# A change to a kernel

A Trainium2 kernel in raw Bass. Each change is traced through the code before it is run; then its result is given, and at the end why.

## The inputs

The reference program's inputs, by name, type and shape:

~~~text
x: float32 [4, 1024, 256]
ctx_2048: float32 [4, 64, 512]
L0_attn_w_qkva: float32 [256, 768]
L0_attn_gamma: float32 [256]
L0_xattn_Wq: float32 [256, 1024]
L0_xattn_Wkv: float32 [512, 2048]
L0_xattn_null_kv: float32 [2, 64]
L0_xattn_Wout: float32 [1024, 256]
L0_xattn_ln_scale: float32 [256]
L0_xattn_ln_bias: float32 [256]
L0_ffn_w_gate: float32 [1024, 256]
L0_ffn_w_up: float32 [1024, 256]
L0_ffn_w_down: float32 [256, 1024]
~~~

## The kernel

This version passes the check below. Parts that the changes do not touch are left out, as marked.

~~~python
from contextlib import ExitStack
import concourse.bass as bass
from concourse import mybir
F32 = mybir.dt.float32
F32R = mybir.dt.float32r
BF16 = mybir.dt.bfloat16
ALU = mybir.AluOpType
ACT = mybir.ActivationFunctionType
AX = mybir.AxisListType
P = 128
MAGIC = 12582912.0
QMAX = 127.0
CLIP = 1e-5
def decoder_layer(nc, x, ctx_in, w_qkva, gamma, Wq, Wkv, null_kv, Wout, ln_scale, ln_bias,
                  w_gate, w_up, w_down, out):
    B, N, D = x.shape
    MK, CTX = ctx_in.shape[1:]
    INNER = Wq.shape[1]
    DH = null_kv.shape[1]
    H = INNER // DH
    FI = w_gate.shape[0]
    T = B * N // P
    TB = N // P
    KD = D // P
    GT = 4
    GN = GT * P
    NG = T // GT
    HC = INNER // P
    J = MK + 1
    BANKS_S = 4
    HB = H // BANKS_S
    CC = CTX // P
    FC = FI // P
    BM = B * MK
    assert (KD, GT, DH, MK, H, N // GN) == (2, 4, 64, 64, 16, 2) and BM == 256 and HB * J <= 512
    x_t = x.rearrange("b n d -> (b n) d").rearrange("(t p) d -> p t d", p=P)
    out_t = out.rearrange("b n d -> (b n) d").rearrange("(t p) d -> p t d", p=P)
    with ExitStack() as stack:
        def sbuf(name, shape, dt=F32):
            return stack.enter_context(nc.sbuf_tensor(name, shape, dt))
        def sem(name):
            return stack.enter_context(nc.semaphore(name))
        psum = stack.enter_context(nc.psum_tensor("psum", [P, 8, 512], F32))
        def bank(b, n=512):
            return psum[:, b, 0:n]
        def banks(b, n):
            return psum[:, b:b + n, :]
        xs = sbuf("xs", [P, T, D])
        VW = sbuf("VW", [P, B, HC, D])
        NP = 5 * H
# ... lines 51 to 54 left out
        wdT = sbuf("wdT", [P, FC, D], BF16)
        ident = sbuf("ident", [P, P])
        ident16 = sbuf("ident16", [P, P], BF16)
        ones = sbuf("ones", [P, P])
        expo = sbuf("expo", [P, 2 * GT])
        wscale = sbuf("wscale", [P, 3])
# ... lines 61 to 90 left out
        qs = sbuf("qs", [P, 2, 2])
        qr = sbuf("qr", [P, 2, 2])
        zw = sbuf("zw", [P, 2, 2])
        hw = sbuf("hw", [P, 2])
        with ExitStack() as early:
            region_w = early.enter_context(nc.sbuf_tensor("region_w", [P, KD * B * H * J], F32))
            region_a = early.enter_context(nc.sbuf_tensor("region_a", [P, GT * D + 4 * KD * GN], F32))
            w1hi = early.enter_context(nc.sbuf_tensor("w1hi", [P, KD, 3 * D], F32R))
            w1lo = early.enter_context(nc.sbuf_tensor("w1lo", [P, KD, 3 * D], F32R))
            xT1hi = early.enter_context(nc.sbuf_tensor("xT1hi", [P, 2, KD, GN], F32R))
            xT1lo = early.enter_context(nc.sbuf_tensor("xT1lo", [P, 2, KD, GN], F32R))
            region_b = early.enter_context(nc.sbuf_tensor("region_b", [P, 2048 + 9216], F32))
# ... lines 103 to 108 left out
        def carve(region, spec):
            views, at = {}, 0
            for name, n in spec:
                views[name] = region[:, at:at + n]
                at += n
            assert at <= region.shape[1], (at, region.shape)
            return views
        GD = GT * D
        a = carve(region_a, [("xn", GD), ("hid", 2 * KD * GN), ("y", 2 * KD * GN)])
        hid = a["hid"].rearrange("p (r k n) -> p r k n", r=2, k=KD)
        y1 = a["y"].rearrange("p (r k n) -> p r k n", r=2, k=KD)
        w1 = a["y"][:, 0:KD * 3 * D].rearrange("p (k n) -> p k n", k=KD)
        c = carve(region_c, [("sg", FI), ("h", FI), ("n", 2 * D // 2),
                             ("nvsel", HC * NP)])
        nvsel = c["nvsel"]
        sg3 = c["sg"]
        n3 = c["n"].bitcast(BF16).rearrange("p (r d) -> p r d", r=2)
# ... lines 126 to 139 left out
        WN = FI * D // P
# ... lines 141 to 150 left out
        pT = s["pT"].rearrange("p (c n) -> p c n", c=HC)
        y2 = s["y"].rearrange("p (r d) -> p r d", r=2)
        z3 = s["z"].rearrange("p (r d) -> p r d", r=2)
        nT3 = s["nT"].bitcast(BF16).rearrange("p (r k n) -> p r k n", r=2, k=KD)
        nh3 = s["nh"].bitcast(BF16)
        h3 = [c["h"], s["e"][:, 0:FI]]
        nhT3 = s["nhT"].bitcast(BF16).rearrange("p (k n) -> p k n", k=FC)
        x_loaded = [sem(f"x_loaded{i}") for i in range(4)]
        w1_loaded = sem("w1_loaded")
        gcol_loaded = sem("gcol_loaded")
        consts_set = sem("consts_set")
# ... lines 162 to 215 left out
        xT2_lo_ready = sem("xT2_lo_ready")
# ... lines 217 to 242 left out
        pT1_psum = sem("pT1_psum")
# ... lines 244 to 246 left out
        pT0_ready = sem("pT0_ready")
        pT1_ready = sem("pT1_ready")
        out_psum = sem("out_psum")
# ... lines 250 to 268 left out
        zw_done = sem("zw_done")
        zq_done = sem("zq_done")
        n3_ready = sem("n3_ready")
        nT_psum = sem("nT_psum")
        nT_ready = sem("nT_ready")
        gate_psum = sem("gate_psum")
        up_psum = sem("up_psum")
        silu_ready = sem("silu_ready")
        h_ready = sem("h_ready")
        hmax_done = sem("hmax_done")
        hq_done = sem("hq_done")
        nh_ready = sem("nh_ready")
        nhT_psum = sem("nhT_psum")
        nhT_ready = sem("nhT_ready")
        down_psum = sem("down_psum")
        x3_done = sem("x3_done")
        stored = sem("stored")
        def positive(value):
            return not isinstance(value, int) or value > 0
        def registers(eng, *values):
            return [value if isinstance(value, int) else eng.to_reg(value) for value in values]
        def tiles(eng, step, first, lo, hi, last, unroll):
            for n in range(first, lo):
                step(n, n % unroll)
            with eng.Fori(lo // unroll, hi // unroll) as i:
                for u in range(unroll):
                    step(unroll * i + u, u)
            for n in range(hi, last):
                step(n, n % unroll)
        def exists(n, count):
            return not isinstance(n, int) or 0 <= n < count
        def upto(n, count):
            return min(n, count) if isinstance(n, int) else n
        def filling(n):
            return isinstance(n, int) and n < 1
        def late(n):
            return isinstance(n, int) and n >= T
        def hidden(n):
            return h3[1 if isinstance(n, int) and n >= T - 5 and (n - (T - 5)) % 2 == 0 else 0]
        def half(n):
            return n >> 1
        def batch(n):
            b = n >> (TB.bit_length() - 1)
            return b if isinstance(b, int) else b.with_bounds(min_val=0, max_val=B - 1)
        S1 = (-2, 2, NG - 2, NG + 1, 2)
        S23 = (-2, 8, T - 4, T + 6, 4)
        block = stack.enter_context(nc.Block())
        @block.sync
        def _(sp):
            sp.dma_start(xs[:, GT * 0:GT * 1, :], x_t[:, GT * 0:GT * 1, :]).then_inc(x_loaded[0], 16)
            sp.dma_start(w1, w_qkva.rearrange("(k p) n -> p k n", p=P)) \
                .then_inc(w1_loaded, 16)
            sp.dma_start(gcol[:, :], gamma.rearrange("(k p) -> p k", p=P),
                 allow_slow_non_contiguous=True) \
                .then_inc(gcol_loaded, 16)
            sp.dma_start(xs[:, GT * 1:GT * 2, :], x_t[:, GT * 1:GT * 2, :]).then_inc(x_loaded[1], 16)
            sp.dma_start(xs[:, GT * 2:GT * 3, :], x_t[:, GT * 2:GT * 3, :]).then_inc(x_loaded[2], 16)
            sp.dma_start(raw[0].rearrange("p (j d) -> p j d", d=D), w_gate.rearrange("(j p) d -> p j d", p=P)) \
                .then_inc(ffn_loaded[0], 16)
            sp.dma_start(raw[1].rearrange("p (j d) -> p j d", d=D), w_up.rearrange("(j p) d -> p j d", p=P)) \
                .then_inc(ffn_loaded[1], 16)
            sp.dma_start(xs[:, GT * 3:, :], x_t[:, GT * 3:, :]).then_inc(x_loaded[3], 16)
            sp.dma_start(raw[2].rearrange("p (j f) -> p j f", f=FI), w_down.rearrange("(j p) f -> p j f", p=P)) \
                .then_inc(ffn_loaded[2], 16)
            sp.dma_start(ctx_raw, ctx_in.rearrange("b m c -> (b m) c").rearrange("(r p) c -> p r c", p=P)) \
                .then_inc(ctx_loaded, 16)
            sp.dma_start(wq_raw, Wq.rearrange("(k p) n -> p k n", p=P)) \
                .then_inc(wq_loaded, 16)
            sp.dma_start(wk, Wkv[:, 0:INNER].rearrange("(k p) n -> p k n", p=P)) \
                .then_inc(wk_loaded, 16)
            sp.dma_start(nk_bc[:, :], null_kv[0:1, :].broadcast_to([P, DH])) \
                .then_inc(null_loaded, 16)
            sp.dma_start(nv[0:DH, :], null_kv[1].rearrange("(d o) -> d o", o=1)) \
                .then_inc(null_loaded, 16)
            sp.dma_start(nv[DH:P, :], null_kv[1].rearrange("(d o) -> d o", o=1)) \
                .then_inc(null_loaded, 16)
            sp.dma_start(wv, Wkv[:, INNER:2 * INNER].rearrange("(k p) n -> p k n", p=P)) \
                .then_inc(wv_loaded, 16)
            sp.dma_start(wout, Wout.rearrange("(c p) n -> p c n", p=P)) \
                .then_inc(wout_loaded, 16)
            sp.dma_start(ls_bc[:, :], ln_scale.rearrange("(o d) -> o d", o=1).broadcast_to([P, D])) \
                .then_inc(ln_loaded, 16)
            sp.dma_start(lb_bc[:, :], ln_bias.rearrange("(o d) -> o d", o=1).broadcast_to([P, D])) \
                .then_inc(ln_loaded, 16)
            with sp.Fori(0, T) as t:
                sp.wait_ge(x3_done, t + 1)
                sp.dma_start(out_t[:, t, :], xs[:, t, :]).then_inc(stored, 16)
            sp.wait_ge(stored, 16 * T)
        @block.gpsimd
        def _(pool):
            pool.memset(expo[:, 0:GT], -0.5).then_inc(consts_set, 1)
            pool.memset(expo[:, GT:2 * GT], 0.5).then_inc(consts_set, 1)
            pool.memset(ident[:, :], 0.0).then_inc(ident_set, 1)
            pool.memset(ident16[:, :], 0.0).then_inc(ident_set, 1)
            pool.wait_ge(ident_set, 2)
            for t in (ident, ident16):
# ... lines 365 to 369 left out
            def rounded(i):
                pool.wait_ge(wrecip_done, 1)
                pool.tensor_scalar(raw[i], raw[i], wrecip[:, i:i + 1], MAGIC, ALU.mult, ALU.add) \
                    .then_inc(magic_added, 1)
                pool.wait_ge(magic_added, i + 1)
                pool.tensor_scalar(raw[i], raw[i], 1.0, -MAGIC, ALU.mult, ALU.add).then_inc(round_done, 1)
# ... lines 376 to 392 left out
            def stages2_3(n, u4):
# ... lines 394 to 411 left out
                                       e[:, :, MK].unsqueeze(1).broadcast_to([P, NP // H, H]),
                                       rden[:, v, :].unsqueeze(1).broadcast_to([P, NP // H, H]), ALU.mult) \
                        .then_inc(p_ready, 1)
                if exists(n - 2, T):
                    count, free = registers(pool, n - 1, n - 3)
                    pool.wait_ge(consts_set, 2)
                    pool.wait_ge(mv4_done, count)
                    if positive(free):
                        pool.wait_ge(z_ready, free)
                    pool.tensor_scalar(sc4[:, u, 0:1], mv4[:, u, 1:2], 1e-5, None, ALU.add).then_inc(ve4_done, 1)
                    pool.wait_ge(ve4_done, n - 1)
                    pool.tensor_tensor(sc4[:, u, 1:2], sc4[:, u, 0:1], expo[:, 0:1], ALU.pow).then_inc(rstd4_done, 1)
# ... lines 424 to 440 left out
                if exists(n - 3, T):
                    count, = registers(pool, n - 2)
                    pool.wait_ge(consts_set, 2)
                    pool.wait_ge(qr_done, count)
                    pool.tensor_scalar(z3[:, v, :], z3[:, v, :], qr[:, v, 1:2], MAGIC, ALU.mult, ALU.add) \
                        .then_inc(zq_done, 1)
                    count, free = registers(pool, n - 2, n - 4)
                    pool.wait_ge(consts_set, 2)
                    pool.wait_ge(zq_done, count)
                    if positive(free):
                        pool.wait_ge(nT_psum, free)
                    pool.tensor_scalar(n3[:, v, :], z3[:, v, :], MAGIC, QMAX, ALU.subtract, ALU.min) \
                        .then_inc(n3_ready, 1)
            tiles(pool, stages2_3, *S23)
        @block.scalar
        def _(act):
            act.preload_act_table(ACT.Sigmoid)
# ... lines 458 to 498 left out
            def put_bd_upper(i):
                act.wait_ge(fT_psum, i + 1)
                act.wait_ge(bd_zero, 1)
                if positive(i - 1):
                    act.wait_ge(fold_psum, i - 1)
                act.activation(bd[0:DH, i % 2, :, 0, :],
                               psum[0:DH, i % 2, 0:BM].rearrange("p (b j) -> p b j", b=B), ACT.Copy) \
                    .then_inc(bd_upper, 1)
            def put_fold_odd(i):
                act.wait_ge(fold_psum, i + 1)
                pair = i % HC
                src = bank(3 + 2 * (i % 2))
                if i < HC:
                    dst = Mhi[:, 1, :, 2 * pair * J:(2 * pair + 2) * J].rearrange("p b (h j) -> p b h j", h=2)
                    act.activation(dst[:, :, :, 0:MK], src.rearrange("p (b h j) -> p b h j", b=B, h=2),
                                   ACT.Copy).then_inc(fold_odd, 1)
                else:
                    act.activation(VW[:, 2:4, pair, :], src.rearrange("p (b n) -> p b n", b=2), ACT.Copy) \
                        .then_inc(fold_odd, 1)
            def norm2(n, slot):
                act.activation(xn2[:, slot, :], xs[:, n, :], ACT.Identity, bias=nmr2[:, bass.ds(n, 1)],
                               scale=rstd2[:, bass.ds(n, 1)]).then_inc(xn2_ready, 1)
            def norm2_pair(q, r):
                if positive(q - 1):
                    act.wait_ge(xT2_psum, q - 1)
                norm2(2 * q, 2 * r)
                norm2(2 * q + 1, 2 * r + 1)
            def xT2_pair(q, r):
                act.wait_ge(xT2_psum, q + 1)
                if positive(4 * q - 4):
                    act.wait_ge(sim_psum, 4 * q - 4)
                act.activation(xT2hi[:, r, :, :], bank(6).rearrange("p (k n) -> p k n", k=KD), ACT.Copy) \
                    .then_inc(xT2_ready, 1)
            def norm_out(n, v):
                act.wait_ge(nmr3_done, n)
                if positive(n - 2):
                    act.wait_ge(x2_done, n - 2)
                act.activation(y2[:, v, :], bank(7, D), ACT.Identity, bias=sc3[:, v, 2:3],
                               scale=sc3[:, v, 1:2]).then_inc(y2_ready, 1)
            def silu_gate(n, v):
                act.wait_ge(gate_psum, n - 4)
                act.wait_ge(zw_done, n - 4)
                if positive(n - 5):
                    act.wait_ge(h_ready, n - 5)
                act.activation(sg3, banks(0, 2).rearrange("p b n -> p (b n)"), ACT.Silu,
                               scale=zw[:, v, 0:1]).then_inc(silu_ready, 1)
            def norm3(n, v):
                act.wait_ge(nmr4_done, n - 2)
                if positive(n - 4):
                    act.wait_ge(n3_ready, n - 4)
                act.activation(z3[:, v, :], xs[:, n - 3, :], ACT.Identity, bias=sc4[:, v, 2:3],
                               scale=sc4[:, v, 1:2]).then_inc(z_ready, 1)
            def input_T(n, u):
                act.wait_ge(nT_psum, n - 3)
                if positive(n - 5):
                    act.wait_ge(up_psum, n - 5)
                act.activation(nT3[:, u, :, :].rearrange("p k n -> p (k n)"), bank(6).bitcast(BF16)[:, 0:D],
                               ACT.Copy).then_inc(nT_ready, 1)
            put_bd_upper(0)
            for i in range(2 * HC):
                if i + 1 < 2 * HC:
                    put_bd_upper(i + 1)
                put_fold_odd(i)
                if i == HC + 1:
                    act.wait_ge(vwn_psum, 1)
                    act.activation(VWnull[:, :], psum[0:NP, 7, 0:D], ACT.Copy).then_inc(vwn_hi, 1)
                    act.wait_ge(nmr2_done, NG)
                if i in (HC + 1, HC + 4):
# ... lines 567 to 571 left out
            def stages2_3(n, u4):
                u, v = u4 % 2, 1 - u4 % 2
                even = u4 % 2 == 0 and exists(n, T - 4)
                if not late(n) and exists(n - 1, T):
                    norm_out(n, v)
                if not late(n) and exists(n - 3, T):
                    norm3(n, v)
                if exists(n, T):
                    act.wait_ge(pT0_psum, n + 1)
                    if positive(n):
                        act.wait_ge(out_psum, n)
                    act.activation(pT[:, 0:HC // 2, :], bank(4).rearrange("p (c n) -> p c n", n=P), ACT.Copy) \
                        .then_inc(pT0_ready, 1)
                    act.wait_ge(pTn_psum, n + 1)
                    act.activation(pTn[:, :], psum[0:NP, 7, D:D + P], ACT.Copy).then_inc(pTn_hi, 1)
                if late(n) and exists(n - 5, T):
                    silu_gate(n, v)
                if exists(n - 6, T):
                    act.wait_ge(qr_done, n - 3)
                    act.activation(hidden(n - 6), hidden(n - 6), ACT.Identity, bias=MAGIC, scale=qr[:, u, 0:1]) \
                        .then_inc(hq_done, 1)
                if not late(n) and exists(n - 5, T):
                    silu_gate(n, v)
                if even:
                    act.wait_ge(xT2_psum, half(n) + 1)
                    norm2(n + 4, 2 * (u4 // 2))
                    norm2(n + 5, 2 * (u4 // 2) + 1)
                if late(n) and exists(n - 1, T):
                    norm_out(n, v)
                if late(n) and exists(n - 3, T):
                    norm3(n, v)
                if late(n) and exists(n - 4, T):
                    input_T(n, u)
                if exists(n - 6, T):
                    act.wait_ge(nhT_psum, n - 5)
                    if positive(n - 6):
                        act.wait_ge(down_psum, n - 6)
                    act.activation(nhT3.rearrange("p k n -> p (k n)"), bank(4).bitcast(BF16), ACT.Copy) \
                        .then_inc(nhT_ready, 1)
                if not late(n) and exists(n - 4, T):
                    input_T(n, u)
                if even:
                    xT2_pair(half(n) + 2, u4 // 2)
                if exists(n + 2, T):
                    act.wait_ge(sim_sub, 2 * (n + 2) + 2)
                    act.activation(e2[:, u, :], e2[:, u, :], ACT.Exp).then_inc(exp_done, 1)
            tiles(act, stages2_3, *S23)
        @block.vector
        def _(dve):
            def absum_of(i):
                dve.wait_ge(ffn_loaded[i], 16)
                dve.tensor_reduce(absum[:, i:i + 1], raw[i], AX.X, ALU.add, apply_absolute_value=True) \
                    .then_inc(absum_done, 1)
            def ternary(i):
                dve.wait_ge(round_done, i + 1)
                dve.tensor_scalar(tern[i], raw[i], 1.0, -1.0, ALU.min, ALU.max).then_inc(tern_ready, 1)
            def xT1_lesser(g, slot):
                dve.wait_ge(xT1_hi, g + 1)
                dve.tensor_tensor(xT1lo[:, slot, :, :], banks(0, 2), xT1hi[:, slot, :, :].bitcast(F32),
                                  ALU.subtract).then_inc(xT1_ready, 1)
# ... lines 632 to 754 left out
            def null_values():
                dve.wait_ge(nvsel_zero, 1)
                for pair in range(HC):
                    for j in range(2):
                        rows = slice(j * DH, (j + 1) * DH)
                        column = nvsel[rows, :].rearrange("p (c m h) -> p c m h", c=HC, h=H)[:, pair, 0::2, 2 * pair + j]
                        dve.tensor_copy(column, nv[rows, :].broadcast_to([DH, 3])).then_inc(nv_set, 1)
            def put_bd_lower(i):
                dve.wait_ge(fT_psum, i + 1)
                dve.wait_ge(bd_zero, 1)
                if positive(i - 1):
                    dve.wait_ge(fold_psum, i - 1)
                dve.tensor_copy(bd[DH:P, i % 2, :, 1, :],
                                psum[DH:P, i % 2, 0:BM].rearrange("p (b j) -> p b j", b=B)) \
                    .then_inc(bd_lower, 1)
# ... lines 770 to 785 left out
            def xT2_lesser(q, r):
                dve.wait_ge(xT2_ready, q + 1)
                dve.tensor_tensor(xT2lo[:, r, :, :], bank(6).rearrange("p (k n) -> p k n", k=KD), xT2hi[:, r, :, :].bitcast(F32),
                                  ALU.subtract).then_inc(xT2_lo_ready, 1)
# ... lines 790 to 804 left out
            def softmax_half(n, hh, u):
                scores = banks(2 * hh, 2)[:, :, 0:HB * J].rearrange("p b (h j) -> p b h j", j=J)
                dve.wait_ge(sim_psum, 2 * n + hh + 1)
                if hh == 0:
                    if positive(2 * n - 2):
                        dve.wait_ge(p_ready, 2 * n - 2)
                dve.tensor_reduce(mx[:, hh, :].rearrange("p (b h) -> p b h", h=HB), scores, AX.X, ALU.max) \
                    .then_inc(max_done, 1)
                dve.wait_ge(max_done, 2 * n + hh + 1)
                dve.tensor_tensor(
                    e2[:, u, hh * 2 * HB * J:(hh + 1) * 2 * HB * J].rearrange("p (b h j) -> p b h j", b=2, j=J),
                    scores,
                    mx[:, hh, :].rearrange("p (b h) -> p b h", h=HB).unsqueeze(3).broadcast_to([P, 2, HB, J]),
                    ALU.subtract).then_inc(sim_sub, 1)
            def exp_sum(n, slot):
                dve.wait_ge(exp_done, n + 1)
                dve.tensor_reduce(den[:, :], e2[:, slot, :].rearrange("p (h j) -> p h j", j=J), AX.X, ALU.add) \
                    .then_inc(den_done, 1)
            def exp_sum_reciprocal(n, slot):
                dve.wait_ge(den_done, n + 1)
                dve.reciprocal(rden[:, slot, :], den[:, :]).then_inc(rden_done, 1)
            def hidden_layer(n, v):
                dve.wait_ge(up_psum, n - 4)
                dve.wait_ge(zw_done, n - 4)
                dve.wait_ge(silu_ready, n - 4)
                if late(n):
                    dve.wait_ge(nh_ready, n - 6)
                    dve.wait_ge(p_ready, 2 * T)
                elif positive(n - 5):
                    dve.wait_ge(nh_ready, n - 5)
                dve.scalar_tensor_tensor(out=hidden(n - 5), in0=banks(2, 2).rearrange("p b n -> p (b n)"),
                                         scalar=zw[:, v, 1:2], in1=sg3, op0=ALU.mult, op1=ALU.mult) \
                    .then_inc(h_ready, 1)
            def residual(n, slot):
                dve.wait_ge(hw_done, n + 1)
                dve.wait_ge(down_psum, n + 1)
                dve.scalar_tensor_tensor(out=xs[:, n, :], in0=bank(5, D), scalar=hw[:, slot:slot + 1],
                                         in1=xs[:, n, :], op0=ALU.mult, op1=ALU.add) \
                    .then_inc(x3_done, 1)
            def stages2_3(n, u4):
                u, v = u4 % 2, 1 - u4 % 2
# ... lines 846 to 855 left out
                if exists(n, T):
                    dve.wait_ge(pTn_hi, n + 1)
                    lo = pTn[2 * H:3 * H, :]
                    dve.tensor_tensor(lo, psum[2 * H:3 * H, 7, D:D + P], lo.bitcast(F32), ALU.subtract) \
                        .then_inc(pTn_ready, 1)
                    dve.wait_ge(pT1_psum, n + 1)
                    if positive(n):
                        dve.wait_ge(out_psum, n)
                    dve.tensor_copy(pT[:, HC // 2:HC, :], bank(5).rearrange("p (c n) -> p c n", n=P)) \
                        .then_inc(pT1_ready, 1)
                if filling(n):
                    softmax_half(n + 2, 1, u)
                if late(n) and exists(n - 5, T):
                    hidden_layer(n, v)
                if exists(n - 6, T):
                    dve.wait_ge(hq_done, n - 5)
                    if positive(n - 6):
                        dve.wait_ge(nhT_psum, n - 6)
                    dve.tensor_scalar(nh3, hidden(n - 6), MAGIC, QMAX, ALU.subtract, ALU.min) \
                        .then_inc(nh_ready, 1)
                if late(n):
                    residual(n - 7, v)
                if not head and exists(n + 1, T):
                    exp_sum(n + 1, v)
                if exists(n - 2, T):
                    count, free = registers(dve, n - 1, n - 3)
                    dve.wait_ge(consts_set, 2)
                    dve.wait_ge(x2_done, count)
                    if positive(free):
                        dve.wait_ge(nmr4_done, free)
                    dve.bn_stats(st4[:, u, :], xs[:, n - 2, :]).then_inc(st4_done, 1)
                if not head and exists(n + 1, T):
# ... lines 888 to 913 left out
                if exists(n - 3, T) or exists(n - 5, T):
# ... lines 915 to 920 left out
                    dve.wait_ge(qs_done, n - 2)
                    dve.reciprocal(qr[:, v, both], qs[:, v, both]).then_inc(qr_done, 1)
                if exists(n - 3, T):
                    dve.tensor_scalar(zw[:, v, :], wscale[:, 0:2], qs[:, v, 1:2], None, ALU.mult) \
                        .then_inc(zw_done, 1)
                if exists(n - 5, T):
                    dve.tensor_scalar(hw[:, v:v + 1], qs[:, v, 0:1], wscale[:, 2:3], None, ALU.mult) \
                        .then_inc(hw_done, 1)
                if exists(n - 6, T) and not (isinstance(n, int) and T - 1 <= n < T + 5):
                    residual(n - 6, u)
            tiles(dve, stages2_3, *S23)
        @block.tensor
        def _(pe):
            def group(dst, terms):
                for i, (lhsT, rhs) in enumerate(terms):
                    mm = pe.matmul(dst, lhsT, rhs, start=i == 0, stop=i == len(terms) - 1)
                return mm
# ... lines 938 to 941 left out
                def project(part, k, b):
                    at = part * D + k * P
                    terms = [(w[:, kk, at:at + P], xT[:, u, kk, :])
                             for w, xT in ((w1hi, xT1hi), (w1lo, xT1hi), (w1hi, xT1lo)) for kk in range(KD)]
                    for i, (lhsT, rhs) in enumerate(terms):
                        if i == 2 * KD:
                            pe.wait_ge(xT1_ready, g + 1)
                        mm = pe.matmul(bank(b), lhsT, rhs, start=i == 0, stop=i == len(terms) - 1)
                    return mm
# ... lines 951 to 999 left out
            def weight_T(i):
                pe.wait_ge(tern_ready, i + 1)
                outer, inner = (FI // P, KD) if i < 2 else (KD, FC)
                for k in range(inner):
                    for o in range(outer):
                        at = (k * outer + o) * P
                        dst = bank(2 + 2 * i + at // 1024).bitcast(BF16)[:, at % 1024:at % 1024 + P]
                        mm = pe.transpose(dst, tern[i][:, (o * inner + k) * P:(o * inner + k + 1) * P], ident16[:, :])
                mm.then_inc(wT_psum, 1)
            def wq_T(part):
                for c_ in range(part * HC // 2, (part + 1) * HC // 2):
                    for k in range(KD):
                        mm = pe.transpose(psum[:, 2 + c_ // 2, (c_ % 2) * D + k * P:(c_ % 2) * D + (k + 1) * P],
                                          wq_raw[:, k, c_ * P:(c_ + 1) * P], ident[:, :])
                mm.then_inc(wqT_psum, 1)
            def kv_T(i):
                pe.wait_ge(ctxT_ready, 1)
                pe.wait_ge(wk_loaded if i < HC else wv_loaded, 16)
                if positive(i - 1):
                    pe.wait_ge(bd_upper, i - 1)
                if positive(i - 1):
                    pe.wait_ge(bd_lower, i - 1)
                w, pair = (wk if i < HC else wv), i % HC
                group(bank(i % 2, BM), [(w[:, k, pair * P:(pair + 1) * P], ctxT[:, k, :]) for k in range(CC)]) \
                    .then_inc(fT_psum, 1)
# ... lines 1025 to 1046 left out
            def pair_T(q, r):
                pe.wait_ge(xn2_ready, 2 * q + 2)
                if positive(q):
                    pe.wait_ge(xT2_lo_ready, q)
                for k in range(KD):
                    for t in range(2):
                        mm = pe.transpose(psum[:, 6, k * 2 * P + t * P:k * 2 * P + (t + 1) * P],
                                          xn2[:, 2 * r + t, k * P:(k + 1) * P], ident[:, :])
                mm.then_inc(xT2_psum, 1)
# ... lines 1056 to 1079 left out
            def scores_half(n, hh, u4, q, b):
                pe.wait_ge(xT2_lo_ready, q + 1)
                if positive(2 * n - 1 + hh):
                    pe.wait_ge(sim_sub, 2 * n - 1 + hh)
                if positive(n - 7):
                    pe.wait_ge((silu_ready, h_ready)[hh], n - 7)
                for g in (2 * hh, 2 * hh + 1):
                    mm = group(bank(g, HB * J),
                               [(xT[:, (u4 // 2) % 2, k, (u4 % 2) * P:(u4 % 2 + 1) * P],
                                 m[:, k, b, g * HB * J:(g + 1) * HB * J])
                                for k in range(KD) for xT, m in ((xT2hi, Mhi), (xT2hi, Mlo), (xT2lo, Mhi))])
                mm.then_inc(sim_psum, 1)
# ... lines 1092 to 1094 left out
            pe.wait_ge(mnull_put, KD)
            pe.wait_ge(xT2_lo_ready, 2)
            def gate_up(n, slot):
                pe.wait_ge(nT_ready, n - 4)
                pe.wait_ge(sim_sub, upto(2 * n + 5, 2 * T))
                if positive(n - 5):
                    pe.wait_ge(silu_ready, n - 5)
                for j in range(2):
                    mm = group(bank(j), [(nT3[:, slot, k, :], wgT[:, k, j * 512:(j + 1) * 512]) for k in range(KD)])
                mm.then_inc(gate_psum, 1)
                pe.wait_ge(sim_sub, upto(2 * n + 6, 2 * T))
                if positive(n - 5):
                    pe.wait_ge(h_ready, n - 5)
                for j in range(2):
                    mm = group(bank(2 + j), [(nT3[:, slot, k, :], wuT[:, k, j * 512:(j + 1) * 512]) for k in range(KD)])
                mm.then_inc(up_psum, 1)
            def input_T(n, u):
                pe.wait_ge(n3_ready, n - 3)
                pe.wait_ge(xT2_lo_ready, upto(half(n) + 2 + u, T // 2))
                if positive(n - 4):
                    pe.wait_ge(nT_ready, n - 4)
                for k in range(KD):
                    mm = pe.transpose(bank(6).bitcast(BF16)[:, k * P:(k + 1) * P], n3[:, u, k * P:(k + 1) * P], ident16[:, :])
                mm.then_inc(nT_psum, 1)
            def stages2_3(n, u4):
                u, v = u4 % 2, 1 - u4 % 2
                if exists(n + 2, T):
# ... lines 1122 to 1126 left out
                if exists(n, T):
                    pe.wait_ge(p_ready, 2 * n + 2)
                    if positive(n):
                        pe.wait_ge(pT0_ready, n)
                    if positive(n - 6):
                        pe.wait_ge(nhT_ready, n - 6)
                    for i in range(HC // 2):
                        mm = pe.transpose(psum[:, 4, i * P:(i + 1) * P], p2[:, u, i * P:(i + 1) * P], ident[:, :])
                    mm.then_inc(pT0_psum, 1)
                    if positive(n):
                        pe.wait_ge(pT1_ready, n)
                    if positive(n - 6):
                        pe.wait_ge(x3_done, n - 6)
                    for i in range(HC // 2):
                        at = (HC // 2 + i) * P
                        mm = pe.transpose(psum[:, 5, i * P:(i + 1) * P], p2[:, u, at:at + P], ident[:, :])
                    mm.then_inc(pT1_psum, 1)
                    if positive(n):
                        pe.wait_ge(y2_ready, n)
                    pe.transpose(psum[0:NP, 7, D:D + P], p2[:, u, H * MK:], ident[:, :]).then_inc(pTn_psum, 1)
                if filling(n):
                    scores_half(n + 2, 1, (u4 + 2) % 4, half(n + 2 - u), batch(n + 2))
                if exists(n + 2, T) and exists(n - 5, T):
                    gate_up(n, v)
                if exists(n, T):
                    pe.wait_ge(pTn_ready, n + 1)
                    pe.wait_ge(pT0_ready, n + 1)
                    for pair in range(HC // 2):
                        pe.matmul(bank(7, D), pT[:, pair, :], VW[:, batch(n), pair, :], start=pair == 0, stop=False)
                if late(n) and exists(n - 4, T):
                    input_T(n, u)
                if exists(n - 6, T):
                    pe.wait_ge(nh_ready, n - 5)
                    pe.wait_ge(pT0_ready, upto(n + 1, T))
                    if positive(n - 6):
                        pe.wait_ge(nhT_ready, n - 6)
                    for k in range(FC):
                        mm = pe.transpose(bank(4).bitcast(BF16)[:, k * P:(k + 1) * P], nh3[:, k * P:(k + 1) * P],
                                          ident16[:, :])
                    mm.then_inc(nhT_psum, 1)
                if not late(n) and exists(n - 4, T):
                    input_T(n, u)
                if exists(n, T):
                    pe.wait_ge(pT1_ready, n + 1)
                    for pair in range(HC // 2, HC):
                        pe.matmul(bank(7, D), pT[:, pair, :], VW[:, batch(n), pair, :], start=False, stop=False)
                    pe.matmul(bank(7, D), pTn[:, :], VWnull[:, :], start=False, stop=True).then_inc(out_psum, 1)
                if u == 0 and exists(n, T - 4):
                    if positive(n - 3):
                        pe.wait_ge(nT_ready, n - 3)
                    pair_T(half(n) + 2, u4 // 2)
                if isinstance(n, int) and n >= T - 1 and exists(n - 4, T):
                    gate_up(n + 1, u)
                if exists(n - 6, T):
                    pe.wait_ge(nhT_ready, n - 5)
                    pe.wait_ge(pT1_ready, upto(n + 1, T))
                    if positive(n - 6):
                        pe.wait_ge(x3_done, n - 6)
                    group(bank(5, D), [(nhT3[:, k, :], wdT[:, k, :]) for k in range(FC)]) \
                        .then_inc(down_psum, 1)
            tiles(pe, stages2_3, *S23)
_INS = ['x', 'ctx_2048', 'L0_attn_w_qkva', 'L0_attn_gamma', 'L0_xattn_Wq', 'L0_xattn_Wkv', 'L0_xattn_null_kv',
        'L0_xattn_Wout', 'L0_xattn_ln_scale', 'L0_xattn_ln_bias', 'L0_ffn_w_gate', 'L0_ffn_w_up', 'L0_ffn_w_down']
def kernel(**inputs):
    import numpy as _np
    import concourse.bacc as _bacc
    from concourse import mybir as _mybir
    from concourse.bass_utils import run_bass_kernel_spmd as _run
    nc = _bacc.Bacc("TRN2", target_bir_lowering=False, num_devices=1)
    arrays, args = {}, []
    for name in _INS:
        a = _np.ascontiguousarray(inputs[name])
        arrays[f"in_{name}_dram"] = a
        args.append(nc.dram_tensor(f"in_{name}_dram", a.shape, _mybir.dt.from_np(a.dtype), kind="ExternalInput").ap())
    shape = arrays["in_x_dram"].shape
    args.append(nc.dram_tensor("out_dram", shape, _mybir.dt.float32, kind="ExternalOutput").ap())
    decoder_layer(nc, *args)
    r = _run(nc, [arrays], core_ids=[0])
    return r.results[0]["out_dram"]
~~~

## The check

Each version is built for the chip and then run in the instruction-level simulator with its race detector on. The run must end, and the outputs must be finite and agree with the reference within bounds. A version can fail by a data race, a semaphore race, a deadlock, NaN or inf, wrong values, a read of memory that it has not written, or a refusal by the build. The simulator fills memory that was never written with NaN and refuses most reads of bytes that still belong to an earlier tile.

## Change 1, to the kernel above

~~~diff
--- before.py
+++ after.py
@@ -4,6 +4,7 @@
 F32 = mybir.dt.float32
 F32R = mybir.dt.float32r
 BF16 = mybir.dt.bfloat16
+I16 = mybir.dt.int16
 ALU = mybir.AluOpType
 ACT = mybir.ActivationFunctionType
 AX = mybir.AxisListType
@@ -119,7 +120,7 @@
         y1 = a["y"].rearrange("p (r k n) -> p r k n", r=2, k=KD)
         w1 = a["y"][:, 0:KD * 3 * D].rearrange("p (k n) -> p k n", k=KD)
         c = carve(region_c, [("sg", FI), ("h", FI), ("n", 2 * D // 2),
-                             ("nvsel", HC * NP)])
+                             ("nvsel", HC * NP), ("nq", FI // 2), ("nhT", FI // 2)])
         nvsel = c["nvsel"]
         sg3 = c["sg"]
         n3 = c["n"].bitcast(BF16).rearrange("p (r d) -> p r d", r=2)
@@ -154,7 +155,8 @@
         nT3 = s["nT"].bitcast(BF16).rearrange("p (r k n) -> p r k n", r=2, k=KD)
         nh3 = s["nh"].bitcast(BF16)
         h3 = [c["h"], s["e"][:, 0:FI]]
-        nhT3 = s["nhT"].bitcast(BF16).rearrange("p (k n) -> p k n", k=FC)
+        nhT3 = [r["nhT"].bitcast(BF16).rearrange("p (k n) -> p k n", k=FC) for r in (s, c)]
+        nq3 = c["nq"].bitcast(I16)
         x_loaded = [sem(f"x_loaded{i}") for i in range(4)]
         w1_loaded = sem("w1_loaded")
         gcol_loaded = sem("gcol_loaded")
@@ -269,7 +271,6 @@
         zw_done = sem("zw_done")
         zq_done = sem("zq_done")
         n3_ready = sem("n3_ready")
-        nT_psum = sem("nT_psum")
         nT_ready = sem("nT_ready")
         gate_psum = sem("gate_psum")
         up_psum = sem("up_psum")
@@ -278,7 +279,6 @@
         hmax_done = sem("hmax_done")
         hq_done = sem("hq_done")
         nh_ready = sem("nh_ready")
-        nhT_psum = sem("nhT_psum")
         nhT_ready = sem("nhT_ready")
         down_psum = sem("down_psum")
         x3_done = sem("x3_done")
@@ -311,7 +311,9 @@
             b = n >> (TB.bit_length() - 1)
             return b if isinstance(b, int) else b.with_bounds(min_val=0, max_val=B - 1)
         S1 = (-2, 2, NG - 2, NG + 1, 2)
-        S23 = (-2, 8, T - 4, T + 6, 4)
+        def steps(step):
+            for n in range(-2, T + 7):
+                step(n, n % 4)
         block = stack.enter_context(nc.Block())
         @block.sync
         def _(sp):
@@ -350,9 +352,22 @@
                 .then_inc(ln_loaded, 16)
             sp.dma_start(lb_bc[:, :], ln_bias.rearrange("(o d) -> o d", o=1).broadcast_to([P, D])) \
                 .then_inc(ln_loaded, 16)
-            with sp.Fori(0, T) as t:
-                sp.wait_ge(x3_done, t + 1)
-                sp.dma_start(out_t[:, t, :], xs[:, t, :]).then_inc(stored, 16)
+            def stages2_3(n, u4):
+                u, v = u4 % 2, 1 - u4 % 2
+                if exists(n - 6, T):
+                    sp.wait_ge(nh_ready, n - 5)
+                    if positive(n - 7):
+                        sp.wait_ge(down_psum, n - 7)
+                    sp.dma_start_transpose(nhT3[u], nh3).then_inc(nhT_ready, 16)
+                if exists(n - 3, T):
+                    sp.wait_ge(n3_ready, n - 2)
+                    if positive(n - 4):
+                        sp.wait_ge(up_psum, n - 4)
+                    sp.dma_start_transpose(nT3[:, v, :, :], n3[:, v, :]).then_inc(nT_ready, 16)
+                if exists(n - 7, T):
+                    sp.wait_ge(x3_done, n - 6)
+                    sp.dma_start(out_t[:, n - 7, :], xs[:, n - 7, :]).then_inc(stored, 16)
+            steps(stages2_3)
             sp.wait_ge(stored, 16 * T)
         @block.gpsimd
         def _(pool):
@@ -412,6 +427,11 @@
                                        e[:, :, MK].unsqueeze(1).broadcast_to([P, NP // H, H]),
                                        rden[:, v, :].unsqueeze(1).broadcast_to([P, NP // H, H]), ALU.mult) \
                         .then_inc(p_ready, 1)
+                if exists(n - 6, T):
+                    pool.wait_ge(hq_done, n - 5)
+                    if positive(n - 6):
+                        pool.wait_ge(nhT_ready, 16 * (n - 6))
+                    pool.tensor_copy(nh3, nq3).then_inc(nh_ready, 1)
                 if exists(n - 2, T):
                     count, free = registers(pool, n - 1, n - 3)
                     pool.wait_ge(consts_set, 2)
@@ -444,14 +464,12 @@
                     pool.wait_ge(qr_done, count)
                     pool.tensor_scalar(z3[:, v, :], z3[:, v, :], qr[:, v, 1:2], MAGIC, ALU.mult, ALU.add) \
                         .then_inc(zq_done, 1)
-                    count, free = registers(pool, n - 2, n - 4)
-                    pool.wait_ge(consts_set, 2)
-                    pool.wait_ge(zq_done, count)
-                    if positive(free):
-                        pool.wait_ge(nT_psum, free)
-                    pool.tensor_scalar(n3[:, v, :], z3[:, v, :], MAGIC, QMAX, ALU.subtract, ALU.min) \
+                    pool.wait_ge(zq_done, n - 2)
+                    if positive(n - 4):
+                        pool.wait_ge(nT_ready, 16 * (n - 4))
+                    pool.tensor_scalar(n3[:, v, :], z3[:, v, :], 1.0, -MAGIC, ALU.mult, ALU.add) \
                         .then_inc(n3_ready, 1)
-            tiles(pool, stages2_3, *S23)
+            steps(stages2_3)
         @block.scalar
         def _(act):
             act.preload_act_table(ACT.Sigmoid)
@@ -548,12 +566,6 @@
                     act.wait_ge(n3_ready, n - 4)
                 act.activation(z3[:, v, :], xs[:, n - 3, :], ACT.Identity, bias=sc4[:, v, 2:3],
                                scale=sc4[:, v, 1:2]).then_inc(z_ready, 1)
-            def input_T(n, u):
-                act.wait_ge(nT_psum, n - 3)
-                if positive(n - 5):
-                    act.wait_ge(up_psum, n - 5)
-                act.activation(nT3[:, u, :, :].rearrange("p k n -> p (k n)"), bank(6).bitcast(BF16)[:, 0:D],
-                               ACT.Copy).then_inc(nT_ready, 1)
             put_bd_upper(0)
             for i in range(2 * HC):
                 if i + 1 < 2 * HC:
@@ -584,12 +596,16 @@
                         .then_inc(pT0_ready, 1)
                     act.wait_ge(pTn_psum, n + 1)
                     act.activation(pTn[:, :], psum[0:NP, 7, D:D + P], ACT.Copy).then_inc(pTn_hi, 1)
+                    act.wait_ge(pT1_psum, n + 1)
+                    act.activation(pT[:, HC // 2:HC, :], bank(5).rearrange("p (c n) -> p c n", n=P), ACT.Copy) \
+                        .then_inc(pT1_ready, 1)
                 if late(n) and exists(n - 5, T):
                     silu_gate(n, v)
                 if exists(n - 6, T):
                     act.wait_ge(qr_done, n - 3)
-                    act.activation(hidden(n - 6), hidden(n - 6), ACT.Identity, bias=MAGIC, scale=qr[:, u, 0:1]) \
-                        .then_inc(hq_done, 1)
+                    if positive(n - 6):
+                        act.wait_ge(nh_ready, n - 6)
+                    act.activation(nq3, hidden(n - 6), ACT.Copy, scale=qr[:, u, 0:1]).then_inc(hq_done, 1)
                 if not late(n) and exists(n - 5, T):
                     silu_gate(n, v)
                 if even:
@@ -600,22 +616,12 @@
                     norm_out(n, v)
                 if late(n) and exists(n - 3, T):
                     norm3(n, v)
-                if late(n) and exists(n - 4, T):
-                    input_T(n, u)
-                if exists(n - 6, T):
-                    act.wait_ge(nhT_psum, n - 5)
-                    if positive(n - 6):
-                        act.wait_ge(down_psum, n - 6)
-                    act.activation(nhT3.rearrange("p k n -> p (k n)"), bank(4).bitcast(BF16), ACT.Copy) \
-                        .then_inc(nhT_ready, 1)
-                if not late(n) and exists(n - 4, T):
-                    input_T(n, u)
                 if even:
                     xT2_pair(half(n) + 2, u4 // 2)
                 if exists(n + 2, T):
                     act.wait_ge(sim_sub, 2 * (n + 2) + 2)
                     act.activation(e2[:, u, :], e2[:, u, :], ACT.Exp).then_inc(exp_done, 1)
-            tiles(act, stages2_3, *S23)
+            steps(stages2_3)
         @block.vector
         def _(dve):
             def absum_of(i):
@@ -828,10 +834,10 @@
                 dve.wait_ge(zw_done, n - 4)
                 dve.wait_ge(silu_ready, n - 4)
                 if late(n):
-                    dve.wait_ge(nh_ready, n - 6)
+                    dve.wait_ge(hq_done, n - 6)
                     dve.wait_ge(p_ready, 2 * T)
                 elif positive(n - 5):
-                    dve.wait_ge(nh_ready, n - 5)
+                    dve.wait_ge(hq_done, n - 5)
                 dve.scalar_tensor_tensor(out=hidden(n - 5), in0=banks(2, 2).rearrange("p b n -> p (b n)"),
                                          scalar=zw[:, v, 1:2], in1=sg3, op0=ALU.mult, op1=ALU.mult) \
                     .then_inc(h_ready, 1)
@@ -858,21 +864,10 @@
                     lo = pTn[2 * H:3 * H, :]
                     dve.tensor_tensor(lo, psum[2 * H:3 * H, 7, D:D + P], lo.bitcast(F32), ALU.subtract) \
                         .then_inc(pTn_ready, 1)
-                    dve.wait_ge(pT1_psum, n + 1)
-                    if positive(n):
-                        dve.wait_ge(out_psum, n)
-                    dve.tensor_copy(pT[:, HC // 2:HC, :], bank(5).rearrange("p (c n) -> p c n", n=P)) \
-                        .then_inc(pT1_ready, 1)
                 if filling(n):
                     softmax_half(n + 2, 1, u)
                 if late(n) and exists(n - 5, T):
                     hidden_layer(n, v)
-                if exists(n - 6, T):
-                    dve.wait_ge(hq_done, n - 5)
-                    if positive(n - 6):
-                        dve.wait_ge(nhT_psum, n - 6)
-                    dve.tensor_scalar(nh3, hidden(n - 6), MAGIC, QMAX, ALU.subtract, ALU.min) \
-                        .then_inc(nh_ready, 1)
                 if late(n):
                     residual(n - 7, v)
                 if not head and exists(n + 1, T):
@@ -926,9 +921,9 @@
                 if exists(n - 5, T):
                     dve.tensor_scalar(hw[:, v:v + 1], qs[:, v, 0:1], wscale[:, 2:3], None, ALU.mult) \
                         .then_inc(hw_done, 1)
-                if exists(n - 6, T) and not (isinstance(n, int) and T - 1 <= n < T + 5):
-                    residual(n - 6, u)
-            tiles(dve, stages2_3, *S23)
+                if exists(n - 7, T) and not late(n):
+                    residual(n - 7, v)
+            steps(stages2_3)
         @block.tensor
         def _(pe):
             def group(dst, terms):
@@ -1095,7 +1090,7 @@
             pe.wait_ge(mnull_put, KD)
             pe.wait_ge(xT2_lo_ready, 2)
             def gate_up(n, slot):
-                pe.wait_ge(nT_ready, n - 4)
+                pe.wait_ge(nT_ready, 16 * (n - 4))
                 pe.wait_ge(sim_sub, upto(2 * n + 5, 2 * T))
                 if positive(n - 5):
                     pe.wait_ge(silu_ready, n - 5)
@@ -1108,14 +1103,6 @@
                 for j in range(2):
                     mm = group(bank(2 + j), [(nT3[:, slot, k, :], wuT[:, k, j * 512:(j + 1) * 512]) for k in range(KD)])
                 mm.then_inc(up_psum, 1)
-            def input_T(n, u):
-                pe.wait_ge(n3_ready, n - 3)
-                pe.wait_ge(xT2_lo_ready, upto(half(n) + 2 + u, T // 2))
-                if positive(n - 4):
-                    pe.wait_ge(nT_ready, n - 4)
-                for k in range(KD):
-                    mm = pe.transpose(bank(6).bitcast(BF16)[:, k * P:(k + 1) * P], n3[:, u, k * P:(k + 1) * P], ident16[:, :])
-                mm.then_inc(nT_psum, 1)
             def stages2_3(n, u4):
                 u, v = u4 % 2, 1 - u4 % 2
                 if exists(n + 2, T):
@@ -1128,15 +1115,13 @@
                     pe.wait_ge(p_ready, 2 * n + 2)
                     if positive(n):
                         pe.wait_ge(pT0_ready, n)
-                    if positive(n - 6):
-                        pe.wait_ge(nhT_ready, n - 6)
                     for i in range(HC // 2):
                         mm = pe.transpose(psum[:, 4, i * P:(i + 1) * P], p2[:, u, i * P:(i + 1) * P], ident[:, :])
                     mm.then_inc(pT0_psum, 1)
                     if positive(n):
                         pe.wait_ge(pT1_ready, n)
-                    if positive(n - 6):
-                        pe.wait_ge(x3_done, n - 6)
+                    if positive(n - 7):
+                        pe.wait_ge(x3_done, n - 7)
                     for i in range(HC // 2):
                         at = (HC // 2 + i) * P
                         mm = pe.transpose(psum[:, 5, i * P:(i + 1) * P], p2[:, u, at:at + P], ident[:, :])
@@ -1153,38 +1138,23 @@
                     pe.wait_ge(pT0_ready, n + 1)
                     for pair in range(HC // 2):
                         pe.matmul(bank(7, D), pT[:, pair, :], VW[:, batch(n), pair, :], start=pair == 0, stop=False)
-                if late(n) and exists(n - 4, T):
-                    input_T(n, u)
-                if exists(n - 6, T):
-                    pe.wait_ge(nh_ready, n - 5)
-                    pe.wait_ge(pT0_ready, upto(n + 1, T))
-                    if positive(n - 6):
-                        pe.wait_ge(nhT_ready, n - 6)
-                    for k in range(FC):
-                        mm = pe.transpose(bank(4).bitcast(BF16)[:, k * P:(k + 1) * P], nh3[:, k * P:(k + 1) * P],
-                                          ident16[:, :])
-                    mm.then_inc(nhT_psum, 1)
-                if not late(n) and exists(n - 4, T):
-                    input_T(n, u)
                 if exists(n, T):
                     pe.wait_ge(pT1_ready, n + 1)
                     for pair in range(HC // 2, HC):
                         pe.matmul(bank(7, D), pT[:, pair, :], VW[:, batch(n), pair, :], start=False, stop=False)
                     pe.matmul(bank(7, D), pTn[:, :], VWnull[:, :], start=False, stop=True).then_inc(out_psum, 1)
                 if u == 0 and exists(n, T - 4):
-                    if positive(n - 3):
-                        pe.wait_ge(nT_ready, n - 3)
                     pair_T(half(n) + 2, u4 // 2)
                 if isinstance(n, int) and n >= T - 1 and exists(n - 4, T):
                     gate_up(n + 1, u)
-                if exists(n - 6, T):
-                    pe.wait_ge(nhT_ready, n - 5)
+                if exists(n - 7, T):
+                    pe.wait_ge(nhT_ready, 16 * (n - 6))
                     pe.wait_ge(pT1_ready, upto(n + 1, T))
-                    if positive(n - 6):
-                        pe.wait_ge(x3_done, n - 6)
-                    group(bank(5, D), [(nhT3[:, k, :], wdT[:, k, :]) for k in range(FC)]) \
+                    if positive(n - 7):
+                        pe.wait_ge(x3_done, n - 7)
+                    group(bank(5, D), [(nhT3[v][:, k, :], wdT[:, k, :]) for k in range(FC)]) \
                         .then_inc(down_psum, 1)
-            tiles(pe, stages2_3, *S23)
+            steps(stages2_3)
 _INS = ['x', 'ctx_2048', 'L0_attn_w_qkva', 'L0_attn_gamma', 'L0_xattn_Wq', 'L0_xattn_Wkv', 'L0_xattn_null_kv',
         'L0_xattn_Wout', 'L0_xattn_ln_scale', 'L0_xattn_ln_bias', 'L0_ffn_w_gate', 'L0_ffn_w_up', 'L0_ffn_w_down']
 def kernel(**inputs):
~~~

### Trace

1. The hunks, in order.
- An `I16` name is added.
- `region_c` gains `nq` and `nhT`, FI//2 words each.
- `nhT3` becomes a list of two buffers (one in `s`, one in `c`), and `nq3` is an int16 view.
- The semaphores `nT_psum` and `nhT_psum` go.
- `tiles(..., *S23)` becomes the Python loop `steps`, n from -2 to T+6.
- SP issues two DMA transposes and one store per step, with `nhT_ready` and `nT_ready` now +16.
- Pool copies `nq3` to `nh3` and subtracts MAGIC without the min.
- ACT loses `input_T` and the bank 4 evacuation, gains the `pT` upper copy, and writes `nq3`.
- DVE loses the `pT` copy and the `nh3` write, waits on `hq_done` before reusing `hidden`, and moves `residual` to tile n-7.
- PE loses the `nhT` and `nT` transposes, waits on multiples of 16, and runs the down product for tile n-7.

2. Shapes. KD = 2 gives D = 256. INNER = 16*64 = 1024, HC = 8. Gate products of two 512-column banks give FI = 1024, so FC = 8. BM = 256 and MK = 64 give B = 4. N = 1024 gives TB = 8 and T = 32. The `c` list was 1024+1024+256+640 = 2944 words and becomes 3968. The declaration of `region_c` is left out, so whether 1024 more words fit, and what shared those bytes, cannot be judged here.

3. Legality of the transposes. `nh3` is [128, 1024] bf16 and `nhT3[u]` is [128, 8, 128]; `n3[:, v, :]` is [128, 256] and its target [128, 2, 128]. The Trainium skill page "DMA: Bandwidth & Descriptors" wants HWDGE, an SBUF destination, 2-byte elements and a partition dimension that is a multiple of 16. All four hold, and every transpose comes from SP, one stream. The block layout, column k*128+p to partition p of block k, is what PE reads. No printed line refuses it.

4. The int16 path. `act.activation(nq3, hidden(n - 6), ACT.Copy, scale=qr[:, u, 0:1])` writes SBUF, and Pool reads it after `hq_done, n - 5`. ACT waits `nh_ready, n - 6` before reusing `nq3`. Is the cast round-to-nearest? The Trainium skill does not say. Integers up to 127 are exact in bf16. Dropping `min` matters only if scaled maxima round above 127, and a last-bit error does not do that.

5. The `nh`/`nhT` pipe. With m = n-6, Pool waits `nhT_ready, 16*m` before rewriting `nh3`, and SP waits `nh_ready, m+1` before DMA m. Hence DMA m starts only after DMA m-1 has posted all 16. With m = 0, 1, 2 the counts are 16, 32, 48 and never mix. The buffer alternates by `u`; PE reads `nhT3[v]` at step n for tile n-7, written at step n-1 with its `u`, the same parity. `down_psum, n - 7` guards reuse after two tiles. This pipe is serial.

6. The `nT` pipe. Is it serial too? With m = n-3, SP runs:
`sp.wait_ge(n3_ready, n - 2)`
`if positive(n - 4): sp.wait_ge(up_psum, n - 4)`
`sp.dma_start_transpose(nT3[:, v, :, :], n3[:, v, :]).then_inc(nT_ready, 16)`
Pool before writing `n3`: `if positive(n - 4): pool.wait_ge(nT_ready, 16 * (n - 4))`.
At step 3 (m = 0) neither guard applies and DMA 0 goes out. At step 4 (m = 1), n-4 = 0, so Pool writes the other `n3` slot with no wait on `nT_ready`, and SP issues DMA 1 after `n3_ready` reaches 2. Nothing waits for DMA 0 to land.
At step 5, Pool waits `nT_ready >= 16` before overwriting the slot DMA 0 reads. PE in `gate_up(5)` waits `nT_ready >= 16*1` before reading the slot DMA 0 writes. Both DMAs may be adding to the semaphore then.

7. Does another path order DMA 1 behind DMA 0? ACT `norm3` waits `nmr4_done` and `n3_ready`, and the attention chain of tile 1 has no link to `nT_ready`. The first PE wait on `nT_ready` is `gate_up(5)`, after DMA 1 may be issued. At a middle step, n = 15, m = 12: SP waits `up_psum >= 11`. Product 10 waited for `nT_ready >= 176`, DMAs 0 to 10, and Pool's wait is also 16*11 = 176. DMA 11 may still be in flight when DMA 12 starts. The interposed `nhT` transpose is not waited for either, and depends on tile 9.
The same skill page says that completion is not FIFO per issuing engine and that two DMAs in flight on one semaphore can satisfy a wait before the first has fully landed. So `16 * (m + 1)` may be met by a mixture. This is a wait that different increments can meet.

8. PSUM. Bank 4 now holds only `pT` transposes and bank 6 only `pair_T`. Bank 5 alternates: PE waits `pT1_ready, upto(n+1, T)` and `x3_done, n-7` before the down product of tile n-7, and the next `pT1` transposes wait `x3_done, n-6`. ACT reads bank 5 after `pT1_psum`. The `out_psum, n` wait before the lower `pT` copy also covers the upper half, later on the same ACT queue. These close.

9. Deadlock. At step n, SP needs `nh_ready` n-5 from Pool step n, which needs `hq_done` from ACT step n, which needs `pT1_psum, n+1`; PE there needs `x3_done, n-7` from DVE step n-1. PE's down product needs SP step n-1, and `gate_up(n)` needs SP step n-2. Each link points back or earlier within the step. In the last steps `late` puts `residual(n - 7, v)` for tiles up to 31 at n = 38, and the `steps` range ends there. No cycle appears in the printed lines.

10. `hw` slots. At step n, DVE writes `hw[:, v:v + 1]` for tile n-5, then outside the late steps runs `residual(n - 7, v)`. Tile n-7's value was written at step n-2 with the same `v`. At n = 7, slot v held tile 0; the new write puts tile 2 there just before tile 0's residual reads it. `hw_done, 1` does not cover that third write. On DVE the skill page "VectorE: DVE Perf Modes" says the DRAIN does not make a same-engine read after a write safe. The read is unordered with the fresh write, and if it sees the new value it is the wrong tile's scale, for steps 7 to 31. In the late steps the residual precedes the write, so slot use is right there.

11. Weighing. Two faults stand on printed lines: the shared count on `nT_ready`, open from steps 4 and 5, and the `hw` overwrite, a data race and a wrong value from step 7. The first is met earlier and holds on every schedule as a missing order. If the detector took one queue's DMAs as completing in order, the `hw` race would be reported instead. The forecast is a semaphore race on `nT_ready`, with a data race as the next candidate.

Verdict before the run: it fails with a semaphore race (chance of passing: 4 in 100).

### Result

The version failed with a semaphore race.

~~~text
SemaphoreRace: SP (I-74) increments semaphore 219:nT_ready from 16 to 32 and is not ordered after PE (I-6183)'s wait for it >= 16, which can be met by SP (I-72) (incremented it to 16) and also by this update: on hardware the wait may pass after either.
~~~

## Trying a fix

Steps 6 and 7 found it: SP I-72 and I-74 are transposes 0 and 1, and PE I-6183 is `gate_up(5)`'s wait for 16. SP must wait for transpose m-1's full count before issuing m. Step 10's separate `hw` overwrite needs its residual moved ahead of the write.

~~~diff
--- before.py
+++ after.py
@@ -364,4 +364,6 @@
                     if positive(n - 4):
                         sp.wait_ge(up_psum, n - 4)
+                    if positive(n - 3):
+                        sp.wait_ge(nT_ready, 16 * (n - 3))
                     sp.dma_start_transpose(nT3[:, v, :, :], n3[:, v, :]).then_inc(nT_ready, 16)
                 if exists(n - 7, T):
@@ -916,4 +918,6 @@
                     dve.wait_ge(qs_done, n - 2)
                     dve.reciprocal(qr[:, v, both], qs[:, v, both]).then_inc(qr_done, 1)
+                if exists(n - 7, T) and not late(n):
+                    residual(n - 7, v)
                 if exists(n - 3, T):
                     dve.tensor_scalar(zw[:, v, :], wscale[:, 0:2], qs[:, v, 1:2], None, ALU.mult) \
@@ -922,6 +926,4 @@
                     dve.tensor_scalar(hw[:, v:v + 1], qs[:, v, 0:1], wscale[:, 2:3], None, ALU.mult) \
                         .then_inc(hw_done, 1)
-                if exists(n - 7, T) and not late(n):
-                    residual(n - 7, v)
             steps(stages2_3)
         @block.tensor
~~~

Each `nT_ready` increment now follows all those that an earlier wait counted. The new wait needs only SP's own previous transpose, so it adds no cycle. The moved residual reads tile n-7's scale before tile n-5's replaces it; PE's down product of that step needs neither the `zw` nor the `hw` write of that step. The int16 rounding, the left-out declaration of `region_c` and waits in left-out lines remain the risks. Chance of passing: 66 in 100.

The patched version failed with a data race.

~~~text
RaceCondition: Single-core race (core 0)
WRITE(hw) without proper synchronization with prior op READ(hw) which is DVE instruction #453, but this WRITE is only synchronized with DVE instructions through #451.
Prior Instruction I-3725 : DVE TensorScalarPtr wait:S[down_psum]>=1 out=[dt.float32@xs_set:[[8192, 128], [1, 256]]] in=[dt.float32@psum_set+2560:[[4096, 128], [1, 256]], dt.float32@hw_set:[[2, 128], [1, 1]], dt.float32@xs_set:[[8192, 128], [1, 256]]] op0=AluOpType.mult reverse0=False op1=AluOpType.add reverse1=False apply_transpose=False is_tensor_scalar_addr=False is_scalar_tensor_tensor=True is_tensor_tensor_scan=False negate_second_output=False  update:S[x3_done]++1
[cut]
~~~

### A second try, on top of the first

The `nT_ready` race no longer shows, and the first patch fell short at `hw`. The message names a write of `hw` after DVE #453, I-3725, which reads it as its scalar and waits `down_psum` >= 1: `residual(0, v)` at step 7. The message is cut after that instruction. The write is tile 2's, two DVE instructions later at most, into the same one of two slots; it is ordered only through #451. `x3_done`, which that residual raises on completion, was waited for by no later DVE line before the write, so queue order alone stood between them. At step n the write for tile n-5 must wait for the residual of tile n-7, which is `x3_done` >= n-6. Placed at the write, the same wait also covers the late steps, where that residual runs earlier in the step.

~~~diff
--- before.py
+++ after.py
@@ -924,4 +924,6 @@
                         .then_inc(zw_done, 1)
                 if exists(n - 5, T):
+                    if positive(n - 6):
+                        dve.wait_ge(x3_done, n - 6)
                     dve.tensor_scalar(hw[:, v:v + 1], qs[:, v, 0:1], wscale[:, 2:3], None, ALU.mult) \
                         .then_inc(hw_done, 1)
~~~

The residual for tile n-7 stands before the write at every step from 7 to 36, so its increment is already queued on DVE and the wait cannot close a cycle. It orders both the read of `hw` and the new value. At steps 5 and 6 the slots are fresh and no wait is emitted. A race later in the run, the int16 rounding and left-out lines remain the risks. Chance of passing: 76 in 100.

The patched version passed the check.

The run bears out both orders: transpose m behind transpose m-1, and the `hw` write behind the residual that read its slot. It cures both faults, though no run tested the new `x3_done` wait without the moved residual, and the patched version was not run on a chip. It gives up the overlap of two `nT` transposes; two more `hw` slots, written and read by tile, could have served instead of the second wait.

## Why change 1 failed

A wait must not be satisfiable by an increment ordered neither after it nor after the increments that it counted; the detector's message rests on that rule. A chip would be harmed too: the Trainium skill's "DMA: Bandwidth & Descriptors" says two DMAs in flight on one semaphore can fill a count before the first has landed, so PE could multiply stale `nT3`. In the original kernel `nT_ready` rose by 1 from ACT, in order.

The second fault's rule, as the check applies it, is that a write over bytes that an earlier DVE instruction reads needs a wait that covers the reader or an explicit drain, even where the write is DVE's own; the race detector's message rests on it. No run shows whether a chip would break that order between a read and a later write on DVE's in-order queue; the wrong scale of step 10 does not depend on it. For `hw`, up to step 30 the original residual read the slot that the same step did not write. Before the next step wrote it, DVE waited `pT1_psum, n + 1`, which PE raised after its own `x3_done` wait. The change moved the residual by one tile, so that it reads the slot that the same step writes, and a wait early in the step no longer lies between the two. In the original's late steps the residual already read the slot that the same step wrote; what ordered them there is in left-out lines.

The trace in hindsight. The forecast was right, and steps 6 and 7 decided it.

Step 10's second fault also stood in the failing code. No run reported it in the form that step 10 gives, a read of the wrong tile's scale: the first patch had already moved the residual ahead of the write. What the run then reported was the opposite order, a write too soon after the read, which was open until the `x3_done` wait.

Step 2 left the space in `region_c` open and step 4 the int16 rounding. The patched version keeps both as the change wrote them, so its pass settles them for this check only. Step 9's freedom from deadlock covered printed lines only; the patched version ran to its end with the two added waits.

To carry over. When compute copies are replaced by DMAs into alternating slots, check whether the DMA of the next slot can be issued before the previous one's 16 increments are in. If so, a wait on their shared semaphore for less than the sum of both is safe only where the later DMA's increments are ordered after that wait or after the increments that it counted.
